# A change to a kernel

A Trainium2 kernel in raw Bass. Each change is traced through the code before it is run; then its result is given, and at the end why.

## The inputs

From the reference program:

~~~python
kernel_name = 'mk_decoder_preln_d4_seqx_r8_53f82c'
~~~

The reference program's inputs, by name, type and shape:

~~~text
x: float32 [16, 128, 128]
ctx_1024: float32 [16, 128, 128]
mask_Bx1xSxS2_bk1: bool [16, 1, 128, 128]
mask_SxS2_ik0: int32 [128, 128]
L0_attn_Wq: float32 [128, 128]
L0_attn_Wk: float32 [128, 128]
L0_attn_Wv: float32 [128, 128]
L0_attn_Wp: float32 [128, 128]
L0_attn_pos_emb_k: float32 [256, 8]
L0_xattn_Wq: float32 [128, 128]
L0_xattn_Wk: float32 [128, 128]
L0_xattn_Wv: float32 [128, 128]
L0_ffn_w_gate: float32 [512, 128]
L0_ffn_w_up: float32 [512, 128]
L0_ffn_w_down: float32 [128, 512]
L1_attn_Wq: float32 [128, 16, 64]
L1_attn_bq: float32 [16, 64]
L1_attn_Wk: float32 [128, 16, 64]
L1_attn_bk: float32 [16, 64]
L1_attn_Wv: float32 [128, 16, 64]
L1_attn_bv: float32 [16, 64]
L1_attn_Wo: float32 [16, 64, 128]
L1_attn_bo: float32 [128]
L1_attn_gamma: float32 [128]
L1_attn_beta: float32 [128]
L1_xattn_Wq: float32 [128, 128]
L1_xattn_bq: float32 [128]
L1_xattn_Wk: float32 [128, 128]
L1_xattn_bk: float32 [128]
L1_xattn_Wv: float32 [128, 128]
L1_xattn_bv: float32 [128]
L1_xattn_Wo: float32 [128, 128]
L1_xattn_bo: float32 [128]
L1_ffn_w1: float32 [512, 128]
L1_ffn_b1: float32 [512]
L1_ffn_w2: float32 [128, 512]
L1_ffn_b2: float32 [128]
L2_attn_Wq: float32 [128, 128]
L2_attn_Wk: float32 [128, 128]
L2_attn_Wv: float32 [128, 128]
L2_attn_Wbeta: float32 [8, 128]
L2_attn_bbeta: float32 [8]
L2_attn_Walpha: float32 [8, 128]
L2_attn_balpha: float32 [8]
L2_attn_Wo: float32 [128, 128]
L2_attn_bo: float32 [128]
L2_xattn_Wq: float32 [128, 128]
L2_xattn_bq: float32 [128]
L2_xattn_Wk: float32 [128, 128]
L2_xattn_bk: float32 [128]
L2_xattn_Wv: float32 [128, 128]
L2_xattn_bv: float32 [128]
L2_xattn_Wo: float32 [128, 128]
L2_xattn_bo: float32 [128]
L2_ffn_router_w: float32 [8, 128]
L2_ffn_router_bias: float32 [8]
L2_ffn_sw1: float32 [128, 256]
L2_ffn_sw3: float32 [128, 256]
L2_ffn_sw2: float32 [256, 128]
L2_ffn_ew1: float32 [8, 128, 128]
L2_ffn_ew2: float32 [8, 128, 128]
L3_attn_Wq: float32 [128, 128]
L3_attn_bq: float32 [128]
L3_attn_Wk: float32 [128, 128]
L3_attn_bk: float32 [128]
L3_attn_Wv: float32 [128, 128]
L3_attn_bv: float32 [128]
L3_attn_q_conv: float32 [128, 4]
L3_attn_k_conv: float32 [128, 4]
L3_attn_v_conv: float32 [128, 4]
L3_attn_Wa: float32 [128, 16]
L3_attn_ba: float32 [16]
L3_attn_Wb: float32 [128, 16]
L3_attn_bb: float32 [16]
L3_attn_Wg: float32 [128, 128]
L3_attn_bg: float32 [128]
L3_attn_gn_scale: float32 [128]
L3_attn_gn_bias: float32 [128]
L3_attn_Wo: float32 [128, 128]
L3_attn_bo: float32 [128]
L3_xattn_Wq: float32 [128, 128]
L3_xattn_bq: float32 [128]
L3_xattn_Wk: float32 [128, 128]
L3_xattn_bk: float32 [128]
L3_xattn_Wv: float32 [128, 128]
L3_xattn_bv: float32 [128]
L3_xattn_Wo: float32 [128, 128]
L3_xattn_bo: float32 [128]
L3_ffn_router_w: float32 [8, 128]
L3_ffn_router_b: float32 [8]
L3_ffn_w1: float32 [8, 128, 512]
L3_ffn_b1: float32 [8, 512]
L3_ffn_w2: float32 [8, 512, 128]
L3_ffn_b2: float32 [8, 128]
L3_ffn_gamma: float32 [128]
L3_ffn_beta: float32 [128]
~~~

## The kernel

This version passes the check below. Parts that the changes do not touch are left out, as marked.

~~~python
from contextlib import ExitStack
import numpy as np
import concourse.bass as bass
from concourse import mybir
F32 = mybir.dt.float32
BF16 = mybir.dt.bfloat16
I32 = mybir.dt.int32
U8 = mybir.dt.uint8
ALU = mybir.AluOpType
ACT = mybir.ActivationFunctionType
AX_X = mybir.AxisListType.X
P = 128
B = 16
GB = 4
GROUPS = B // GB
T = GB * P
H = 16
HD = 8
STRIP = 32
HG = 4
# ... lines 21 to 24 left out
SMALL = ("L0a",)
CROSS3 = ("L0x", "L1x", "L2x")
HALVES = 8
CROSS = ("L0x", "L1x", "L2x", "L3x")
PHASES = ("L0a", "L0x", "L0f", "L1a", "L1x", "L1f", "L2a", "L2x", "L2f", "L3a", "scan", "L3o", "L3x", "L3f")
# ... lines 30 to 37 left out
CHUNK = 16
def sections(parts):
    at, out = 0, {}
# ... lines 41 to 44 left out
W_PARTS = [
    ("L0a", [("q", 512), ("k", 512), ("v", 128), ("o", 128), ("pe", 256)]),
    ("L0x", [("q", 128), ("k", 128), ("v", 128)]),
# ... lines 48 to 52 left out
    ("L2x", [("q", 128), ("k", 128), ("v", 128), ("o", 128)]),
    ("L2f", [("sw1", 256), ("sw3", 256), ("sw2", 256), ("router", 8), ("ew1", 1024), ("ew2", 1024)]),
    ("L3a", [("q", 128), ("k", 128), ("v", 128), ("g", 128), ("a", 16), ("b", 16), ("o", 128)]),
    ("L3x", [("q", 128), ("k", 128), ("v", 128), ("o", 128)]),
    ("L3f", [("w1", 512), ("w2", 512)]),
]
W_AT, W_ALL = sections([(f"{p}.{n}", w) for p, parts in W_PARTS for n, w in parts])
# ... lines 60 to 66 stand in the diff
    + [("L3x.bq", 1), ("L3x.bk", 1), ("L3f.b1", 4)])
R_AT, R_ALL = sections([
    ("L1a.bv", 1024), ("L1a.bo", 128), ("L1a.gamma", 128), ("L1a.beta", 128),
    ("L1x.bv", 128), ("L1x.bo", 128), ("L1f.b1", 512), ("L1f.b2", 128),
    ("L2a.gates", 16), ("L2a.bo", 128), ("L2x.bv", 128), ("L2x.bo", 128), ("L2f.bias", 8),
    ("L3a.bo", 128), ("L3x.bv", 128), ("L3x.bo", 128),
    ("L3f.b2", 128), ("L3f.gamma", 128), ("L3f.beta", 128), ("rank", 8)])
K_AT, K_ALL = sections([("ident", P), ("tri", P), ("cos", P), ("sin", P), ("heads", P)])
class Signal:
    def __init__(self, sem, per, phases, pre):
        self.sem, self.per, self.before = sem, per, {}
        total = 0
        for phase in phases:
            total += pre.get(phase, 0)
            self.before[phase] = total
            total += per.get(phase, 0) * passes(phase)
    def at(self, phase, it, k=0):
        return it * self.per[phase] + (self.before[phase] + k + 1)
def passes(phase):
    return P // (2 * CHUNK) if phase == "scan" else GROUPS
def decoder(nc, x, ctx_t, mask1, mask3, w_all, cols, rows, consts, out, phases=PHASES):
    with ExitStack() as stack:
        def sb(name, shape, dt=F32):
            return stack.enter_context(nc.sbuf_tensor(name, shape, dt))
        def sem(name):
            return stack.enter_context(nc.semaphore(name))
        def signal(name, per, pre={}):
            return Signal(sem(name), per, phases, pre)
        def tile(ap, n=GB):
            return ap.rearrange("p (b d) -> p b d", b=n)
# ... lines 97 to 101 left out
        XN = sb("XN", [P, GB, P])
        XNT = sb("XNT", [P, T])
        CTX = sb("CTX", [P, T])
        QK = sb("QK", [P, 2 * HG, T])
        QT = QK[:, 0:HG, :]
        KT = QK[:, HG:2 * HG, :]
        VE2 = sb("VE2", [P, 2, GB, H, HD + 1])
# ... lines 109 to 116 left out
        RD = sb("RD", [P, 64])
        ST = sb("ST", [P, GB, 6])
        MV = sb("MV", [P, GB, 2])
        VEPS = sb("VEPS", [P, 2, GB])
        RSTD = sb("RSTD", [P, 2, GB])
# ... lines 122 to 134 left out
        SS = sb("SS", [P, 2, GB])
        AM = sb("AM", [P, 2, GB])
        QS = sb("QS", [P, 2, GB])
        DQ = sb("DQ", [P, 4, GB])
        WSC = sb("WSC", [P, 3, 3])
        SG = sb("SG", [P, 8, GB * 16])
        BIG = sb("BIG", [P, 16384])
# ... lines 142 to 149 left out
        KN = BIG[:, 0:1024].rearrange("p (n t) -> p n t", n=2)
        QN = BIG[:, 1024:2048].rearrange("p (n t) -> p n t", n=2)
        KM = BIG[:, 2048:6144].rearrange("p (n i r t) -> p n i r t", n=2, i=GB, r=4)
# ... lines 153 to 158 left out
        HID = BIG[:, 10240:12288].rearrange("p (b n) -> p b n", b=GB)
# ... lines 160 to 162 left out
        ACC = BIG[:, 2048:2560].rearrange("p (b d) -> p b d", b=GB)
# ... lines 164 to 166 left out
        TAPS = BIG[:, 5120:6656].rearrange("p (m n t) -> p m n t", m=3, n=4)
        GT = QT.rearrange("p g t -> p (g t)")
        SQ = BIG[:, 0:2048].rearrange("p (f t) -> p f t", f=16)
        SK = BIG[:, 2048:4096].rearrange("p (f t) -> p f t", f=16)
# ... lines 171 to 174 left out
        SAB = BIG[:, 8704:8960].rearrange("p (h t) -> p h t", h=2)
        HIST = W[:, 6208:10304].rearrange("p (c t f e) -> p c t f e", c=2, t=CHUNK, f=16)
# ... lines 177 to 180 left out
        SKK = BIG[:, 14336:16384].rearrange("p (f t) -> p f t", f=16)
# ... lines 182 to 187 left out
        PSA = stack.enter_context(nc.psum_tensor("PSA", [P, 8, T], F32))
        PS = [PSA[:, n, :] for n in range(8)]
        scratch = {n: nc.dram_tensor(f"scratch_{n}", (B, P, P), F32, kind="Internal").ap() for n in "qkvo"}
        scratch.update({n: nc.dram_tensor(f"scratch_{n}", (B, H, P), F32, kind="Internal").ap() for n in "ab"})
        def w(name, lo=0, width=None):
            at, full = W_AT[name]
            return W[:, at + lo:at + lo + (full if width is None else width)]
        def col(name, k=0, parts=P):
            return COLS[0:parts, C_AT[name][0] + k:C_AT[name][0] + k + 1]
# ... lines 197 to 215 left out
        cross = lambda n: each(CROSS3, n)
# ... lines 217 to 232 left out
        xqt_psum = signal("xqt_psum", each(BIT))
        xqt_ready = signal("xqt_ready", each(BIT))
        other_stats = {"L1a": 1, "L3f": 1, "L1f": 2}
        stats_ready = signal("stats_ready", other_stats)
        rstd_ready = signal("rstd_ready", other_stats)
        k_psum = signal("k_psum", {**each(SMALL, HG), "L1a": 8, **cross(1)})
        q_psum = signal("q_psum", {**each(SMALL, HG), "L1a": 8, **cross(1)})
        v_psum = signal("v_psum", {**each(SMALL), "L1a": 8, **cross(1)})
        k_ready = signal("k_ready", {"L0a": HG, "L1a": 16, "L2a": 4, **cross(1)})
        km_ready = signal("km_ready", cross(1))
        q_ready = signal("q_ready", {**each(SMALL, HG), "L1a": 8, **cross(1)})
        v_ready = signal("v_ready", {**each(SMALL), "L1a": 8, **cross(1)})
        units = {**each(attention, GB * HG), **cross(HALVES)}
        units2 = {**units, "L2a": GB * 2}
        quarters = {**units, **cross(2 * HALVES)}
        s1_psum = signal("s1_psum", units)
        max_taken = signal("max_taken", units)
        shifted = signal("shifted", units)
        exp_ready = signal("exp_ready", units)
        t_psum = signal("t_psum", quarters)
# ... lines 253 to 258 left out
        y_psum = signal("y_psum", {**each([p for p in PHASES if p not in ("scan", "L3a", "L0x")]), "L1a": GB})
        y_taken = signal("y_taken", {"L1a": GB}, {"L1a": 1})
        x_updated = signal("x_updated", each([p for p in PHASES if p not in ("scan", "L3a")]), {phases[0]: 1})
# ... lines 262 to 269 left out
        some_diag = signal("some_diag", {"L0x": 1})
        some_psum = signal("some_psum", {"L0x": 1})
        some_ready = signal("some_ready", {"L0x": 1})
# ... lines 273 to 334 left out
        def kd_zeroed(p):
            return sum(q in run[1:run.index(p) + 1] for q in ("L0f", "L1f"))
# ... lines 337 to 344 left out
        def _(sp):
# ... lines 346 to 348 left out
            for n, (p, parts) in enumerate(W_PARTS):
                if p == "L1a":
                    if "L0x" in run:
                        sp.dma_start(CTX[:], ctx_t[:, 0:T]).then_inc(ctx_loaded.sem, 16)
                    if "L0a" in run:
                        sp.wait_ge(x_updated.sem, x_updated.before["L0a"] + GROUPS)
# ... lines 355 to 362 left out
            for p in run:
                if p in CROSS:
                    with sp.Fori(1 if p == "L0x" else 0, GROUPS) as it:
                        used = proj_psum if p == "L3x" else v_psum
                        sp.wait_ge(used.sem, used.at(p, it, -1))
                        sp.dma_start(CTX[:], ctx_t[:, bass.ds(it * T, T)]).then_inc(ctx_loaded.sem, 16)
# ... lines 369 to 378 left out
                if p == "scan":
                    sp.wait_ge(stored.sem, stored.before["L3a"] + 80 * GROUPS)
# ... lines 381 to 388 left out
            if final not in ("L3a", "scan"):
                sp.wait_ge(x_updated.sem, x_updated.before[final] + GROUPS)
# ... lines 391 to 393 left out
        def _(pool):
# ... lines 395 to 399 left out
            def ln_root(p, it):
                pool.wait_ge(ln_stats.sem, ln_stats.at(p, it))
                pool.tensor_tensor(RSTD[:, 0, :], VEPS[:, 0, :], HALF[:], ALU.pow).then_inc(ln_rstd.sem, 1)
            def masked_keys(p, new):
                pool.wait_ge(k_ready.sem, k_ready.at(p, new))
                for r in range(4):
                    ins = pool.tensor_scalar(KM[:, new % 2, :, r, :], tile(KN[:, new % 2, :]), col("lane", r), None, ALU.mult)
                ins.then_inc(km_ready.sem, 1)
# ... lines 408 to 410 left out
            for p in run:
# ... lines 412 to 414 left out
                if p not in LN_PHASES:
                    continue
                if p in ("L0f", "L1f") and p != run[0]:
                    pool.wait_ge(x_updated.sem, x_updated.before[p])
                    pool.memset(BIG[:, 0:8192], 0.0).then_inc(kd_zero, 1)
                if p == "L1a":
                    if p != run[0]:
                        pool.wait_ge(x_updated.sem, x_updated.before["L1a"])
                    pool.memset(V1[:, :, :, 64:65], 1.0).then_inc(setup_pool, 1)
                if p in before_loop:
                    ln_root(p, BEFORE_LOOP)
                if p == "L0a":
                    pool.wait_ge(masks_loaded, 32)
# ... lines 428 to 437 stand in the diff
                    with pool.Fori(0, GROUPS - 1) as it:
                        ln_root(p, it)
                        root(p, it, 1)
                        root(p, it + 1, 0)
                    ln_root(p, GROUPS - 1)
                    root(p, GROUPS - 1, 1)
                    continue
                with pool.Fori(0, GROUPS) as it:
                    ln_root(p, it)
# ... lines 447 to 449 left out
        def _(pe):
# ... lines 451 to 480 left out
            def product_v(p, it, u):
# ... lines 482 to 488 left out
                elif g == 0 and i == 0:
                    pe.wait_ge(x_updated.sem, x_updated.at(p, it, -1))
# ... lines 491 to 527 left out
            def keys(p, g):
                pe.matmul(PS[K_BANK[g]], w(f"{p}.k", g * P, P), XNT[:], start=True, stop=True).then_inc(k_psum.sem, 1)
            def values(p):
                for i in range(GB):
                    mm = pe.matmul(PS[V_BANK][:, tok(i)], XNT[:, tok(i)], w(f"{p}.v"), start=True, stop=True)
                mm.then_inc(v_psum.sem, 1)
            def queries(p, new, g):
                if g:
                    pe.wait_ge(k_ready.sem, k_ready.at(p, new, g * k_ready.per[p] // HG - 1))
                pe.matmul(PS[Q_BANK[g]], w(f"{p}.q", g * P, P), XNT[:], start=True, stop=True).then_inc(q_psum.sem, 1)
            def small_first(p):
                pe.wait_ge(xnt_ready.sem, xnt_ready.at(p, -1))
                for g in range(HG):
                    keys(p, g)
                values(p)
                for g in range(HG):
                    queries(p, 0, g)
            def small(p, it, more):
                def fill(u):
                    if u == UNITS - 2:
                        pe.wait_ge(xnt_ready.sem, xnt_ready.at(p, it))
                        keys(p, 0)
                        keys(p, 1)
                    if u == UNITS - 1:
                        keys(p, 2)
                pe.wait_ge(v_ready.sem, v_ready.at(p, it))
                pe.wait_ge(k_ready.sem, k_ready.at(p, it, k_ready.per[p] - 1))
# ... lines 555 to 570 left out
                if more:
                    pe.wait_ge(xnt_ready.sem, xnt_ready.at(p, it))
                    keys(p, 3)
                    values(p)
# ... lines 575 to 583 left out
            def cross_attention(p):
                freed = None
                def misc():
                    if freed:
                        pe.wait_ge(freed[0].sem, freed[1])
                    return PS[7]
                def project_keys(new, bank):
                    pe.wait_ge(ctx_loaded.sem, ctx_loaded.at(p, new, 15))
                    pe.matmul(bank, w(f"{p}.k"), CTX[:], start=True, stop=True).then_inc(k_psum.sem, 1)
                def project_queries(new, bank):
                    pe.wait_ge(xnt_ready.sem, xnt_ready.at(p, new - 1))
                    pe.matmul(bank, w(f"{p}.q"), XNT[:], start=True, stop=True).then_inc(q_psum.sem, 1)
                def project_values(new, bank):
                    for i in range(GB):
                        mm = pe.matmul(bank[:, tok(i)], CTX[:, tok(i)], w(f"{p}.v"), start=True, stop=True)
                    mm.then_inc(v_psum.sem, 1)
                def next_xnt(event, bank):
                    pe.wait_ge(xn_ready.sem, xn_ready.at(p, event))
                    for i in range(GB):
                        mm = pe.transpose(bank[:, tok(i)], XN[:, i, :], ident)
                    mm.then_inc(xnt_psum.sem, 1)
                def scores(m):
                    it, e = m // HALVES, m % HALVES
                    i, h = e // 2, e % 2
# ... lines 608 to 613 stand in the diff
                    if p == "L1x":
                        for n in range(2):
                            pe.matmul(tile(banks[n]), NEGI[:], mid(MKB[:, it * GB + i, :]), start=True, stop=False, skip_group_check=True)
                    for n in range(2):
                        r = strip_of(2 * h + n)
                        mm = pe.matmul(banks[n], QN[r, it % 2, tok(i)], KM[r, it % 2, i].rearrange("p r t -> p (r t)"),
                                       start=p != "L1x", stop=True, skip_group_check=True)
# ... lines 621 to 629 left out
                def product(m):
                    it, n, h = m // HALVES, m // 2, m % 2
                    if m % HALVES == 0:
                        pe.wait_ge(v_ready.sem, v_ready.at(p, it))
                    if h == 0 and n:
                        pe.wait_ge(ov_ready.sem, ov_ready.at(p, 0, n - 1))
                    for c in range(2):
                        pe.wait_ge(p_ready.sem, p_ready.at(p, 0, 2 * m + c))
                        for j in range(4):
                            mm = pe.matmul(PS[6][STRIP * j:STRIP * j + HD + 1, tok(2 * h + c)], VE2[:, it % 2, n % GB, 8 * h + 4 * c + j, :],
                                           PT[:, m % 2, c, tok(j)], start=True, stop=True)
                    mm.then_inc(pv_done.sem, 1)
                def values_back(n):
                    bank = misc()
                    pe.wait_ge(ov_ready.sem, ov_ready.at(p, 0, n))
                    for c in range(4):
                        mm = pe.transpose(bank[:, tok(c)], OVS[:, n % 2, tok(c)], ident)
                    mm.then_inc(ov_psum.sem, 1)
                    return on_ready, on_ready.at(p, 0, n)
# ... lines 649 to 652 left out
                        mm = pe.transpose(bank[:, tok(i)], ON[:, i, :], ident)
                    mm.then_inc(ot_psum.sem, 1)
                    return ot_ready, ot_ready.at(p, it)
                def project(it):
                    bank = misc()
                    for i in range(GB):
                        mm = pe.matmul(bank[:, tok(i)], OT[:, tok(i)], w(f"{p}.o"), start=True, stop=True)
                    mm.then_inc(y_psum.sem, 1)
# ... lines 661 to 667 stand in the diff
                for m in range(GROUPS * HALVES):
                    it, e = m // HALVES, m % HALVES
                    more = it + 1 < GROUPS
                    if m + 3 < GROUPS * HALVES:
                        scores(m + 3)
                    if e == 1 and more:
                        project_keys(it + 1, misc())
                        freed = k_ready, k_ready.at(p, it + 1)
                    if e == 3 and more:
                        project_queries(it + 1, misc())
                        freed = q_ready, q_ready.at(p, it + 1)
# ... lines 679 to 688 stand in the diff
                        freed = xnt_ready, xnt_ready.at(p, 0)
                    if e == 1 and it and p != "L0x":
                        freed = outputs(it - 1)
                    if e == 3 and it and p != "L0x":
                        freed = project(it - 1)
                    if e == 5 and p == "L0x":
                        bank = misc()
                        pe.wait_ge(some_diag.sem, some_diag.at(p, it))
                        pe.matmul(bank, ONESB[:], DIAG, start=True, stop=True).then_inc(some_psum.sem, 1)
                        freed = some_ready, some_ready.at(p, it)
                    if e == 7 and more:
                        next_xnt(it + 1, misc())
                        freed = xnt_ready, xnt_ready.at(p, it + 1)
                freed = values_back(GROUPS * GB - 1)
                if p != "L0x":
                    freed = outputs(GROUPS - 1)
                    project(GROUPS - 1)
            def l1_attention(p, it):
                pe.wait_ge(y_taken.sem, y_taken.at(p, it, -1))
                pe.wait_ge(xnt_ready.sem, xnt_ready.at(p, it - 1))
                for c in range(8):
# ... lines 710 to 712 left out
                    if c >= 4:
                        pe.wait_ge(k_ready.sem, k_ready.at(p, it, 2 * (c - 4) + 1))
                    pe.matmul(PS[4 + c % 4], w("L1a.k", c * P, P), XNT[:], start=True, stop=True).then_inc(k_psum.sem, 1)
                for c in range(8):
                    if c < 4:
                        pe.wait_ge(q_ready.sem, q_ready.at(p, it, 4 + c))
                    else:
                        pe.wait_ge(v_ready.sem, v_ready.at(p, it, c - 4))
                    pe.matmul(PS[c % 4], XNT[:, tok(c // 2)], w("L1a.v", (c % 2) * T, T), start=True, stop=True).then_inc(v_psum.sem, 1)
                pe.wait_ge(k_ready.sem, k_ready.at(p, it, 15))
                pe.wait_ge(v_ready.sem, v_ready.at(p, it, 7))
# ... lines 724 to 738 left out
            def bit_ffn(p, it):
# ... lines 740 to 744 left out
                if p == "L0f":
                    pe.wait_ge(x_updated.sem, x_updated.at(p, it, -1))
# ... lines 747 to 767 left out
            def linear_attention(p, it):
# ... lines 769 to 779 left out
                pe.wait_ge(x_updated.sem, x_updated.at(p, it, -1))
# ... lines 781 to 792 left out
                pe.wait_ge(k_ready.sem, k_ready.at(p, it, 3))
# ... lines 794 to 813 left out
            def experts(p, it):
# ... lines 815 to 819 left out
                pe.wait_ge(x_updated.sem, x_updated.at(p, it, -1))
# ... lines 821 to 846 left out
            def delta_inputs(p, new):
                pe.wait_ge(xnt_ready.sem, xnt_ready.at(p, new - 1))
# ... lines 849 to 851 left out
            def delta_gates(p, new):
# ... lines 853 to 856 left out
            def delta_project(p, it, more):
# ... lines 858 to 864 left out
                head_of = const("heads")[:, 0:P:HD]
# ... lines 866 to 886 left out
            def one_head(p, it):
                pe.wait_ge(xnt_ready.sem, xnt_ready.at(p, it - 1))
                pe.wait_ge(ctx_loaded.sem, ctx_loaded.at(p, it, 15))
                pe.matmul(PS[0], w("L3x.k"), CTX[:], start=True, stop=True)
                for i in range(GB):
                    pe.matmul(PS[2][:, tok(i)], CTX[:, tok(i)], w("L3x.v"), start=True, stop=True)
# ... lines 893 to 908 left out
                pe.wait_ge(x_updated.sem, x_updated.at(p, it, -1))
# ... lines 910 to 912 left out
            def relu_ffn(p, it):
# ... lines 914 to 917 left out
                pe.wait_ge(x_updated.sem, x_updated.at(p, it, -1))
# ... lines 919 to 925 left out
            for p in run:
                if p in W_PHASE:
                    pe.wait_ge(loaded[W_PHASE.index(p)], 16)
                if p == "scan":
                    continue
                if p == "L3a":
                    pe.wait_ge(taps_ready, 1)
                if p in ("L0f", "L1f"):
                    weight_means(quantised.index(p) + 1)
# ... lines 935 to 940 stand in the diff
                if p == "L3a":
                    delta_inputs(p, 0)
                    delta_gates(p, 0)
# ... lines 944 to 952 stand in the diff
                    with pe.Fori(0, GROUPS - 1) as it:
                        small(p, it, True)
                    small(p, GROUPS - 1, False)
                    continue
                with pe.Fori(0, GROUPS) as it:
                    bodies[p](p, it)
        @block.scalar
        def _(act):
            act.wait_ge(inputs_loaded, 48)
            def xnt_next(p, it):
                act.wait_ge(xnt_psum.sem, xnt_psum.at(p, it))
                act.activation(XNT[:], PS[7 if p in CROSS3 and it is not BEFORE_LOOP else XNT_BANK.get(p, 2)], ACT.Copy).then_inc(xnt_ready.sem, 1)
            def exponentials(p, it, scale):
                def exp(u):
                    act.wait_ge(shifted.sem, shifted.at(p, it, u))
                    act.activation(PQ[u % 2], PQ[u % 2], ACT.Exp, scale=scale).then_inc(exp_ready.sem, 1)
                exp(0)
                for u in range(UNITS):
                    if u + 1 < UNITS:
                        exp(u + 1)
# ... lines 973 to 986 left out
            def keys(p, new, g):
                act.wait_ge(k_psum.sem, k_psum.at(p, new, g))
                act.activation(KT[:, g, :], PS[K_BANK[g]], ACT.Identity, bias=col(f"{p}.bk", g)).then_inc(k_ready.sem, 1)
            def small(p, it, more):
                act.wait_ge(q_ready.sem, q_ready.at(p, it, HG - 1))
                for j in range(2):
                    for ins in spread_q(act.copy, j):
                        pass
                    ins.then_inc(qd_ready.sem, 1)
# ... lines 996 to 1003 left out
                exponentials(p, it, float(HD) ** -0.5)
                if more:
                    keys(p, it + 1, 0)
                    keys(p, it + 1, 1)
                act.wait_ge(ot_psum.sem, ot_psum.at(p, it))
                act.activation(OT[:], PS[5], ACT.Copy).then_inc(ot_ready.sem, 1)
                if more:
                    keys(p, it + 1, 2)
                    keys(p, it + 1, 3)
            def cross_attention(p):
                func = ACT.Relu if p == "L0x" else ACT.Identity
                def keys(new, bank):
                    act.wait_ge(k_psum.sem, k_psum.at(p, new))
                    act.activation(KN[:, new % 2, :], bank, func, bias=col(f"{p}.bk")).then_inc(k_ready.sem, 1)
                def queries(new, bank):
                    act.wait_ge(q_psum.sem, q_psum.at(p, new))
                    act.activation(QN[:, new % 2, :], bank, func, bias=col(f"{p}.bq")).then_inc(q_ready.sem, 1)
                def exp(m):
                    act.wait_ge(shifted.sem, shifted.at(p, 0, m))
                    act.activation(PH[:, m % 2, :], PH[:, m % 2, :], ACT.Exp, scale=float(HD) ** -0.5).then_inc(exp_ready.sem, 1)
# ... lines 1024 to 1027 left out
                        act.wait_ge(t_psum.sem, t_psum.at(p, 0, 2 * m + c))
                        act.activation(PT[:, m % 2, c, :], PS[4 + c], ACT.Copy).then_inc(p_ready.sem, 1)
                def outputs(it):
                    act.wait_ge(ot_psum.sem, ot_psum.at(p, it))
                    act.activation(OT[:], PS[7], ACT.Copy).then_inc(ot_ready.sem, 1)
                def values_out(n):
                    act.wait_ge(pv_done.sem, pv_done.at(p, 0, 2 * n + 1))
# ... lines 1035 to 1041 stand in the diff
                for m in range(GROUPS * HALVES):
                    it, e = (m - 1) // HALVES, (m - 1) % HALVES
                    more = it + 1 < GROUPS
                    if m and e == 1 and more:
# ... lines 1046 to 1056 stand in the diff
                        outputs(it - 1)
                    if m and e == 5 and p == "L0x":
                        act.wait_ge(some_psum.sem, some_psum.at(p, it))
                        act.activation(SOME[:, it, :], PS[7], ACT.Copy).then_inc(some_ready.sem, 1)
                    if m and e == 7 and more:
                        xnt_next(p, it + 1)
                values_out(GROUPS * GB - 1)
                if p != "L0x":
                    outputs(GROUPS - 1)
            def l1_attention(p, it):
                for c in range(8):
                    act.wait_ge(k_psum.sem, k_psum.at(p, it, c))
                    for r in range(2):
                        half = slice(64 * r, 64 * r + 64)
                        act.activation(K1[half, c, :, r, :], tile(PS[4 + c % 4][half]), ACT.Identity,
                                       bias=col("L1a.bk", c)[half]).then_inc(k_ready.sem, 1)
                exponentials(p, it, 64.0 ** -0.5)
            def input_squares(p, new):
                act.wait_ge(xn_ready.sem, xn_ready.at(p, new - 1))
                for i in range(GB):
                    ins = act.activation(QK[:, 4 + i, 0:P], XN[:, i, :], ACT.Square, accum_out=SS[:, 0, i:i + 1])
                ins.then_inc(squares_ready.sem, 1)
            def bit_ffn(p, it, more):
# ... lines 1080 to 1083 left out
                for i in range(GB):
                    if p == "L0f":
                        act.wait_ge(h_psum.sem, h_psum.at(p, it, i))
                        act.activation(HID[:, i, :], PS[i], ACT.Silu, scale=DQ[:, 0, i:i + 1]).then_inc(act_ready.sem, 1)
# ... lines 1088 to 1090 left out
                if p == "L1f":
                    act.wait_ge(act_ready.sem, act_ready.at(p, it, GB - 1))
                    for i in range(GB):
                        ins = act.activation(QK[:, i, :], HID[:, i, :], ACT.Square, accum_out=SS[:, 1, i:i + 1])
                    ins.then_inc(squares_ready.sem, 1)
# ... lines 1096 to 1100 left out
            def linear_attention(p, it):
                act.wait_ge(gates_biased.sem, gates_biased.at(p, it))
                act.activation(SG[:, 1, :], SG[:, 0, :], ACT.Exp, scale=-1.0).then_inc(gates_exp.sem, 1)
# ... lines 1104 to 1107 left out
                act.activation(SG[:, 5, 0:32], PS[1][:, 0:32], ACT.Exp, scale=-1.0).then_inc(decay_ready.sem, 1)
                act.wait_ge(proj_ready.sem, proj_ready.at(p, it, 0))
                for j in range(4):
                    r = strip_of(j)
                    act.copy(KD.rearrange("p (i g) j t -> p i g j t", g=HG)[r, :, 0:2, j, :],
                             KT[r, 0:2].rearrange("p g (i t) -> p i g t", i=GB)).then_inc(k_ready.sem, 1)
# ... lines 1114 to 1127 left out
            def delta_project(p, it):
                act.wait_ge(proj_psum.sem, proj_psum.at(p, it, 1))
                act.activation(GT[:, bass.ds(it * T, T)], PS[3], ACT.Silu, bias=col("L3a.bg"))
# ... lines 1131 to 1137 left out
                for m, n in enumerate("ab"):
                    act.activation(PR[0:H, m, :], PS[4 + m][0:H, :], ACT.Sigmoid, bias=col(f"L3a.b{n}", 0, H)
                                   ).then_inc(ab_ready.sem, 1)
            def one_head(p, it):
                act.wait_ge(proj_psum.sem, proj_psum.at(p, it))
                act.activation(KT[:, 0, :], PS[0], ACT.Identity, bias=col("L3x.bk"))
                act.activation(QT[:, 0, :], PS[1], ACT.Identity, bias=col("L3x.bq")).then_inc(kq_ready.sem, 1)
# ... lines 1145 to 1151 left out
            def relu_ffn(p, it):
                for c in range(4):
                    act.wait_ge(h_psum.sem, h_psum.at(p, it, c))
                    act.activation(HIDT[:, c, :], PS[c], ACT.Relu, bias=col("L3f.b1", c)).then_inc(act_ready.sem, 1)
# ... lines 1156 to 1158 left out
            def chunk_inputs(it, c):
                act.copy(SP9[:, c, :, :, HD], chunk_of(SV, it, c))
# ... lines 1161 to 1169 left out
            for p in run:
# ... lines 1171 to 1185 left out
                if p in SMALL:
                    for g in range(HG):
                        keys(p, 0, g)
# ... lines 1189 to 1191 left out
                if p in CROSS3:
                    cross_attention(p)
# ... lines 1194 to 1203 left out
        def _(dve):
# ... lines 1205 to 1210 left out
            dve.nop().then_inc(x_updated.sem, 1)
# ... lines 1212 to 1223 left out
            def next_normed(p, it):
# ... lines 1225 to 1230 left out
                for i in range(GB):
                    ins = dve.tensor_scalar(XN[:, i, :], seq(next_group(it), i), MV[:, i, 0:1], RSTD[:, 0, i:i + 1],
                                            ALU.subtract, ALU.mult)
                ins.then_inc(xn_ready.sem, 1)
            def add_to_x(p, it, y, bias=None):
                if bias is not None:
                    dve.tensor_tensor(tile(TMP[:]), y, mid(bias), ALU.add)
                    dve.drain()
                    y = tile(TMP[:])
                dve.tensor_tensor(seqs(it), seqs(it), y, ALU.add).then_inc(x_updated.sem, 1)
# ... lines 1241 to 1250 left out
            def normalise(p, it, i):
# ... lines 1252 to 1254 left out
                dve.reciprocal(rd, o[:, :, HD])
                dve.drain()
                dve.tensor_tensor(ON[:, i, :].rearrange("p (h d) -> p h d", h=H), o[:, :, 0:HD], last(rd, HD),
# ... lines 1258 to 1283 left out
            def values(p, new):
                dve.wait_ge(v_psum.sem, v_psum.at(p, new))
                dve.tensor_copy(VE[:, :, :, 0:HD], PS[V_BANK].rearrange("p (b h d) -> p b h d", b=GB, h=H)).then_inc(v_ready.sem, 1)
            def queries(p, new, g):
                dve.wait_ge(q_psum.sem, q_psum.at(p, new, g))
                dve.tensor_scalar(QT[:, g, :], PS[Q_BANK[g]], col(f"{p}.bq", g), None, ALU.add).then_inc(q_ready.sem, 1)
            def small(p, it, more):
                dve.drain()
                for j in range(2, 4):
                    for ins in spread_q(dve.tensor_copy, j):
                        pass
                    ins.then_inc(qd_ready.sem, 1)
# ... lines 1296 to 1301 left out
                if more:
                    values(p, it + 1)
# ... lines 1304 to 1310 left out
            def cross_attention(p):
                def values(new, bank):
                    dve.wait_ge(v_psum.sem, v_psum.at(p, new))
                    dst = VE2[:, new % 2, :, :, 0:HD]
                    src = bank.rearrange("p (b h d) -> p b h d", b=GB, h=H)
                    if p == "L0x":
                        ins = dve.tensor_scalar(dst, src, 0.0, None, ALU.max)
                    else:
                        for i in range(GB):
                            ins = dve.tensor_tensor(dst[:, i], src[:, i], row(f"{p}.bv").rearrange("p (h d) -> p h d", h=H), ALU.add)
                    ins.then_inc(v_ready.sem, 1)
                def queries(new, bank):
                    dve.wait_ge(q_psum.sem, q_psum.at(p, new))
                    dve.scalar_tensor_tensor(QN[:, new % 2, :], bank, col("L1x.bq"), SOME[:, new, :], ALU.add, ALU.mult
# ... lines 1325 to 1334 left out
                def normalise(n):
# ... lines 1336 to 1339 left out
                    dve.reciprocal(rd, o[:, :, HD])
                    dve.drain()
                    if i == 0 and it and p != "L0x":
                        dve.wait_ge(ot_psum.sem, ot_psum.at(p, it - 1))
                    dve.tensor_tensor(ON[:, i, :].rearrange("p (h d) -> p h d", h=H), o[:, :, 0:HD], last(rd, HD),
                                      ALU.mult).then_inc(on_ready.sem, 1)
                    if i == GB - 1 and p == "L0x":
# ... lines 1347 to 1349 left out
                    dve.wait_ge(y_psum.sem, y_psum.at(p, it))
                    add_to_x(p, it, tile(PS[7]), row(f"{p}.bo"))
                def some_kept(it):
                    dve.tensor_reduce(FULL[:, 0, :], MKB[:, it * GB:(it + 1) * GB, :], AX_X, ALU.min)
                    dve.drain()
                    dve.tensor_scalar(FULL[:, 1, :], FULL[:, 0, :], -1.0, 1.0, ALU.mult, ALU.add)
                    dve.drain()
# ... lines 1357 to 1372 stand in the diff
                    if e == 2 and p == "L0x":
                        if it == 0:
                            dve.wait_ge(mask_ready, 1)
                        some_kept(it)
                    if e == 5 and p == "L1x" and more:
                        queries(it + 1, PS[7])
                    if e == 5 and it and p != "L0x":
# ... lines 1380 to 1382 left out
                    if e == 7 and more:
                        values(it + 1, PS[7])
# ... lines 1385 to 1388 left out
                if p != "L0x":
                    update(GROUPS - 1)
            def residual(p, it, bias):
                dve.drain()
                dve.tensor_tensor(tile(RES[:]), XN[:], mid(bias), ALU.add)
            def l1_attention(p, it):
                residual(p, it, row("L1a.bo"))
                for c in range(8):
                    dve.wait_ge(q_psum.sem, q_psum.at(p, it, c))
                    dve.tensor_scalar(Q1[:, c, :], PS[c % 4], col("L1a.bq", c), None, ALU.add).then_inc(q_ready.sem, 1)
                for c in range(8):
                    dve.wait_ge(v_psum.sem, v_psum.at(p, it, c))
                    i, h8 = c // 2, 8 * (c % 2)
                    dve.tensor_tensor(V1[:, i, h8:h8 + 8, 0:64], PS[c % 4].rearrange("p (h d) -> p h d", h=8),
                                      row("L1a.bv")[:, h8 * 64:h8 * 64 + 512].rearrange("p (h d) -> p h d", h=8),
                                      ALU.add).then_inc(v_ready.sem, 1)
# ... lines 1405 to 1457 left out
            def quantise_weights(p, value):
                dve.wait_ge(loaded[W_PHASE.index(p)], 16)
# ... lines 1460 to 1476 left out
            def quantise_input(p, new):
                dve.drain()
                magnitudes(XN[:], 0, slice(0, GB))
                factors(p, new, 0, P)
                for ins in rounded(XN, 0):
                    pass
                ins.then_inc(xq_ready.sem, 1)
                for m in range(2):
                    ins = dve.tensor_scalar(DQ[:, m, :], AM[:, 0, :], WSC[:, 1, m:m + 1], 1.0 / 127.0, ALU.mult, ALU.mult)
                if p == "L0f":
                    ins.then_inc(dq_ready.sem, 1)
                dve.drain()
            def bit_ffn(p, it, more):
# ... lines 1490 to 1503 left out
                for ins in rounded(HID, 1):
                    ins.then_inc(hq_ready.sem, 1)
# ... lines 1506 to 1511 left out
                for i in range(GB):
                    if p == "L0f":
                        ins = dve.scalar_tensor_tensor(seq(it, i), PS[4][:, tok(i)], DQ[:, 2, i:i + 1], seq(it, i), ALU.mult, ALU.add)
                    else:
                        dve.scalar_tensor_tensor(TMP[:, tok(i)], PS[4][:, tok(i)], DQ[:, 2, i:i + 1], row("L1f.b2"), ALU.mult, ALU.add)
                if p == "L0f":
                    ins.then_inc(x_updated.sem, 1)
# ... lines 1519 to 1574 left out
            def experts(p, it):
# ... lines 1576 to 1582 left out
                dve.tensor_tensor(sel, s, mid(row("L2f.bias")), ALU.add)
# ... lines 1584 to 1621 left out
                for e in range(8):
                    dve.wait_ge(expert_psum.sem, expert_psum.at(p, it, e))
                    for i in range(GB):
                        ins = dve.scalar_tensor_tensor(ACC[:, i, :], PS[2 + e % 2][:, tok(i)], SG[:, 3, 8 * i + e:8 * i + e + 1],
                                                       ACC[:, i, :], ALU.mult, ALU.add)
                    ins.then_inc(expert_used.sem, 1)
# ... lines 1628 to 1630 left out
            def delta_project(p, it):
                next_moments(p, it)
                dve.wait_ge(proj_psum.sem, proj_psum.at(p, it))
                for m, n in enumerate("qkv"):
                    dve.tensor_scalar(XP[:, m, :, 3:3 + P], tile(PS[m]), col(f"L3a.b{n}"), None, ALU.add).then_inc(xp_ready.sem, 1)
# ... lines 1636 to 1645 left out
                for m, t in enumerate((TMP, TMP2)):
                    ins = dve.tensor_copy(t[:].rearrange("p (b h d) -> p b h d", b=GB, h=H),
                                          last(NORM.rearrange("p (b m h) -> p b m h", b=GB, m=2)[:, :, m], HD))
                ins.then_inc(norm_inverse.sem, 1)
                dve.wait_ge(inverse_psum.sem, inverse_psum.at(p, it))
                dve.tensor_tensor(CV[:, 0:2, :], CV[:, 0:2, :], PSA[:, 6:8, :], ALU.mult).then_inc(store_ready.sem, 1)
            def scan():
# ... lines 1653 to 1658 left out
                for h in range(2):
                    ins = dve.scalar_tensor_tensor(SKK[:, 8 * h:8 * h + 8, :], SK[:, 8 * h:8 * h + 8, :], -1.0, mid(SAB[:, h, :], 8),
                                                   ALU.mult, ALU.mult)
                ins.then_inc(scan_inputs, 1)
                with dve.Fori(0, passes("scan")) as it:
                    step_op = lambda n, op, h: scan_step.at("scan", it, 8 * n + 2 * op + h)
                    rows_of = lambda h: slice(HD * h, HD * h + HD)
                    def chunk_outputs(c):
# ... lines 1667 to 1669 left out
                        queries = CK[:, c, 2].rearrange("p t (h e) -> p (t h) e", h=2).unsqueeze(2).to_broadcast([P, 2 * CHUNK, HD, HD])
# ... lines 1671 to 1674 left out
                    for n in range(2 * CHUNK):
                        c, t = n // CHUNK, n % CHUNK
                        before = HIST[:, (n - 1) // CHUNK % 2, (n - 1) % CHUNK]
                        key = lambda m, h: CK[:, c, m, t, rows_of(h)].unsqueeze(1).to_broadcast([P, HD, HD])
                        if t == 0:
                            dve.wait_ge(chunk_ready.sem, chunk_ready.at("scan", it, c))
                        for h in range(2):
                            if n:
                                dve.wait_ge(scan_step.sem, step_op(n - 1, 3, h))
                            dve.tensor_tensor(SP9[:, c, t, rows_of(h), 0:HD], before[:, rows_of(h)], key(1, h), ALU.mult
# ... lines 1685 to 1688 left out
                        for h in range(2):
                            dve.wait_ge(scan_step.sem, step_op(n, 1, h))
                            dve.tensor_tensor(ST2[:, rows_of(h)], last(SU[:, rows_of(h)], HD), key(0, h), ALU.mult
                                              ).then_inc(scan_step.sem, 1)
                        for h in range(2):
                            dve.wait_ge(scan_step.sem, step_op(n, 2, h))
                            dve.scalar_tensor_tensor(HIST[:, c, t, rows_of(h)], before[:, rows_of(h)], CA[:, c, t, h:h + 1],
# ... lines 1696 to 1704 left out
                dve.tensor_scalar(RD[:, 0:2], RD[:, 0:2], 1.0 / (P * HD), None, ALU.mult)
                dve.drain()
                dve.tensor_tensor(RD[:, 4:6], RD[:, 0:2], RD[:, 0:2], ALU.mult)
                dve.tensor_scalar(RD[:, 2:4], RD[:, 2:4], 1.0 / (P * HD), 1e-5, ALU.mult, ALU.add)
# ... lines 1709 to 1711 left out
                for h in range(2):
                    ins = dve.tensor_scalar(both[:, h], both[:, h], RD[:, h:h + 1], RD[:, 8 + h:9 + h], ALU.subtract, ALU.mult)
                ins.then_inc(scan_done, 1)
            def delta_out(p, it):
                dve.tensor_scalar(TMP[:], YT[:, bass.ds(it * T, T)], col("L3a.scale"), col("L3a.bias"), ALU.mult, ALU.add)
# ... lines 1717 to 1754 left out
            for n, p in enumerate(run):
                if p == "scan":
                    scan()
                    continue
                if p in ("L0f", "L1f"):
                    quantise_weights(p, quantised.index(p) + 1)
# ... lines 1761 to 1764 left out
                if p == "L3a":
                    for m, n in enumerate("qkv"):
                        for tap in range(4):
                            ins = dve.tensor_scalar(TAPS[:, m, tap, :], ident, col(f"L3a.conv{n}", tap), None, ALU.mult)
                    ins.then_inc(taps_ready, 1)
# ... lines 1770 to 1783 left out
                if p in BIT:
# ... lines 1785 to 1788 left out
                    continue
                if p in CROSS3:
                    cross_attention(p)
                    continue
                if p in SMALL:
                    values(p, 0)
# ... lines 1795 to 1799 left out
                    continue
                with dve.Fori(0, GROUPS) as it:
                    bodies[p](p, it)
def strips(a, heads=16, width=HD):
    a = a.reshape(*a.shape[:-1], heads, width)
    out = np.zeros((*a.shape[:-1], STRIP), a.dtype)
    out[..., :width] = a
    return out.reshape(*a.shape[:-2], heads * STRIP)
def chunks(a):
    n = a.shape[0] // P
    return a.reshape(n, P, a.shape[1]).transpose(1, 0, 2).reshape(P, -1)
def neighbours(a):
    return a.reshape(a.shape[0], -1, 2)[:, :, ::-1].reshape(a.shape)
def tables():
    k = np.zeros((P, K_ALL), np.float32)
    def put(name, a):
        k[:, K_AT[name][0]:K_AT[name][0] + P] = a
    put("ident", np.eye(P))
    put("tri", np.triu(np.ones((P, P))))
    half = 8
    inv = (1.0 / 10000.0 ** (np.arange(half, dtype=np.float32) / np.float32(half))).astype(np.float32)
    freqs = (np.arange(P, dtype=np.float32)[:, None] * inv[None, :]).astype(np.float32)
    cos, sin = np.zeros((P, P), np.float32), np.zeros((P, P), np.float32)
    for r in range(P):
        d = r % STRIP
        if d < 16:
            cos[r] = np.cos(freqs[:, d // 2])
            sin[r] = np.sin(freqs[:, d // 2]) * (-1.0 if d % 2 == 0 else 1.0)
    put("cos", cos)
    put("sin", sin)
    put("heads", np.kron(np.eye(H), np.ones((HD, HD))))
    return k
def lay_out(inp):
    a = {k: np.asarray(v) for k, v in inp.items()}
    parts = {}
    parts["L0a.q"], parts["L0a.k"], parts["L0a.v"] = strips(a["L0_attn_Wq"].T), strips(a["L0_attn_Wk"].T), a["L0_attn_Wv"].T
    for n in "qkv":
        parts[f"L0x.{n}"], parts[f"L1x.{n}"], parts[f"L2x.{n}"] = a[f"L0_xattn_W{n}"].T, a[f"L1_xattn_W{n}"].T, a[f"L2_xattn_W{n}"]
    parts["L0a.o"] = a["L0_attn_Wp"].T
    table = np.zeros((4, STRIP, 2 * P), np.float32)
    for r in range(4):
        table[r, :HD, :] = a["L0_attn_pos_emb_k"][(np.arange(2 * P) - (P - 1) - r) % (2 * P)].T
    parts["L0a.pe"] = table.reshape(P, 2 * P)
    parts["L0f.gate"], parts["L0f.up"] = a["L0_ffn_w_gate"].T, a["L0_ffn_w_up"].T
    parts["L0f.down"] = chunks(a["L0_ffn_w_down"].T)
    for n in "qkv":
        parts[f"L1a.{n}"] = a[f"L1_attn_W{n}"].reshape(P, 1024)
    parts["L1a.o"] = chunks(a["L1_attn_Wo"].reshape(1024, P))
# ... lines 1848 to 1853 left out
    parts["L2a.gates"] = np.concatenate([a["L2_attn_Wbeta"].T, a["L2_attn_Walpha"].T], 1)
# ... lines 1855 to 1857 left out
    for n in ("ew1", "ew2"):
        parts[f"L2f.{n}"] = a[f"L2_ffn_{n}"].transpose(1, 0, 2).reshape(P, -1)
# ... lines 1860 to 1862 left out
        parts[f"L3x.{n}"] = a[f"L3_xattn_W{n}"]
    parts["L3f.w1"], parts["L3f.w2"] = a["L3_ffn_w1"][0], chunks(a["L3_ffn_w2"][0])
    w = np.concatenate([parts[n] for n in W_AT], 1)
    c = {}
    for p in SMALL:
        for n in "qk":
            c[f"{p}.b{n}"] = np.zeros((P, HG), np.float32)
# ... lines 1870 to 1875 stand in the diff
        c[f"L3x.b{n}"] = a[f"L3_xattn_b{n}"][:, None]
    for n in "qkvg":
        c[f"L3a.b{n}"] = a[f"L3_attn_b{n}"][:, None]
    c["L3a.scale"], c["L3a.bias"] = a["L3_attn_gn_scale"][:, None], a["L3_attn_gn_bias"][:, None]
    for n in "ab":
        c[f"L3a.b{n}"] = np.concatenate([a[f"L3_attn_b{n}"], np.zeros(P - H, np.float32)])[:, None]
    for n in "qkv":
        c[f"L3a.conv{n}"] = a[f"L3_attn_{n}_conv"]
    c["L3f.b1"] = a["L3_ffn_b1"][0].reshape(4, P).T
    cols = np.concatenate([c[n] for n in C_AT], 1)
    r = {"L1a.bv": a["L1_attn_bv"], "L2a.gates": np.concatenate([a["L2_attn_bbeta"], a["L2_attn_balpha"]]),
         "L2f.bias": a["L2_ffn_router_bias"], "L1f.b1": a["L1_ffn_b1"], "L1f.b2": a["L1_ffn_b2"],
         "L3f.b2": a["L3_ffn_b2"][0], "rank": np.arange(8, 0, -1, dtype=np.float32)}
# ... lines 1889 to 1893 left out
    rows = np.concatenate([r[n].reshape(-1) for n in R_AT])[None, :]
    return {"x": a["x"], "ctx_t": a["ctx_1024"].transpose(2, 0, 1).reshape(P, B * P),
# ... lines 1896 to 1901 left out
def kernel(**inputs):
    import concourse.bacc as bacc
    from concourse.bass_utils import run_bass_kernel_spmd
    arrays = {n: np.ascontiguousarray(a) for n, a in lay_out(inputs).items()}
# ... lines 1906 to 1909 left out
~~~

## The check

Each version is built for the chip and then run in the instruction-level simulator with its race detector on. The run must end, and the outputs must be finite and agree with the reference within bounds. A version can fail by a data race, a semaphore race, a deadlock, NaN or inf, wrong values, a read of memory that it has not written, or a refusal by the build. The simulator fills memory that was never written with NaN and refuses most reads of bytes that still belong to an earlier tile. The race detector takes semaphore waits and drains, with what follows from them, as order. Queue order serves between TensorE's matmuls and transposes, except in the row-tile case below; on another engine it does not order a compute instruction's write after an earlier compute instruction's read, whatever the distance. It also counts as data races, when nothing orders them, two engines on one PSUM bank and 32-partition quadrant, reads included; two matmuls from different row tiles of one tiling mode into one bank and quadrant; and two Pool instructions in which different Q7 cores both read or both write the same 16 partitions, the cores being counted from each operand's start partition. A wait on an engine's compute instruction covers its earlier compute instructions. Most reads of SBUF or PSUM bytes last written under another tensor's name are refused, padding included.

## Change 1, to the kernel above

~~~diff
--- before.py
+++ after.py
@@ -60,7 +60,7 @@
 W_PHASE = [p for p, _ in W_PARTS]
 C_AT, C_ALL = sections(
     [(f"{p}.{n}", HG) for p in SMALL for n in ("bq", "bk")]
-    + [(f"{p}.{n}", 1) for p in CROSS3 for n in ("bq", "bk")] + [("lane", 4)]
+    + [(f"{p}.{n}", 1) for p in CROSS3 for n in ("bq", "bk")] + [(f"{p}.bklane", 4) for p in CROSS3] + [("lane", 4)]
     + [("L1a.bq", 8), ("L1a.bk", 8)]
     + [(f"L3a.{n}", 1) for n in ("bq", "bk", "bv", "bg", "scale", "bias", "ba", "bb")]
     + [(f"L3a.conv{n}", 4) for n in "qkv"]
@@ -428,10 +428,9 @@
                     pool.tensor_copy(MKB[:], MASK1[:]).then_inc(mask_ready, 1)
                 if p in CROSS3:
                     ln_root(p, 0)
-                    for new in range(GROUPS):
+                    for new in range(1, GROUPS):
                         masked_keys(p, new)
-                        if new:
-                            ln_root(p, new)
+                        ln_root(p, new)
                     continue
                 if p == "L1f":
                     root(p, 0, 0)
@@ -608,6 +607,8 @@
                     if e == 0:
                         pe.wait_ge(q_ready.sem, q_ready.at(p, it))
                         pe.wait_ge(km_ready.sem, km_ready.at(p, it))
+                    if m == 0:
+                        pe.wait_ge(k_ready.sem, k_ready.at(p, 0))
                     if m >= 2:
                         pe.wait_ge(shifted.sem, shifted.at(p, 0, m - 2))
                     banks = [PS[2 * (m % 2) + n] for n in range(2)]
@@ -661,7 +662,9 @@
                     return x_updated, x_updated.at(p, it)
                 project_keys(0, PS[4])
                 project_queries(0, PS[5])
-                project_values(0, PS[6])
+                project_values(0, PS[7])
+                freed = v_ready, v_ready.at(p, 0)
+                pe.wait_ge(x_updated.sem, x_updated.before[p])
                 for m in range(3):
                     scores(m)
                 transposes(0)
@@ -679,10 +682,10 @@
                     if e == 5 and more:
                         project_values(it + 1, misc())
                         freed = v_ready, v_ready.at(p, it + 1)
+                    if e % 2 == 0 and m:
+                        freed = values_back(m // 2 - 1)
                     if m + 1 < GROUPS * HALVES:
                         transposes(m + 1)
-                    if e % 2 == 0 and m:
-                        freed = values_back(m // 2 - 1)
                     product(m)
                     if e == 1 and it == 0:
                         next_xnt(0, misc())
@@ -935,6 +938,9 @@
                     pe.wait_ge(wq_ready, quantised.index(p) + 1)
                 if p == "L1a":
                     pe.wait_ge(setup_pool, 2)
+                if p in CROSS3:
+                    cross_attention(p)
+                    continue
                 pe.wait_ge(x_updated.sem, x_updated.before[p])
                 if p in before_loop_t:
                     transpose_next(p, BEFORE_LOOP)
@@ -944,9 +950,6 @@
                     with pe.Fori(0, GROUPS - 1) as it:
                         delta_project(p, it, True)
                     delta_project(p, GROUPS - 1, False)
-                    continue
-                if p in CROSS3:
-                    cross_attention(p)
                     continue
                 if p in SMALL:
                     small_first(p)
@@ -1035,7 +1038,10 @@
                     if n >= 2:
                         act.wait_ge(ov_psum.sem, ov_psum.at(p, 0, n - 2))
                     act.activation(OVS[:, n % 2, :], PS[6], ACT.Copy).then_inc(ov_ready.sem, 1)
-                keys(0, PS[4])
+                act.wait_ge(k_psum.sem, k_psum.at(p, 0))
+                for r in range(2):
+                    ins = act.activation(KM[:, 0, :, r, :], tile(PS[4]), func, scale=col("lane", r), bias=col(f"{p}.bklane", r))
+                ins.then_inc(k_ready.sem, 1)
                 if p != "L1x":
                     queries(0, PS[5])
                 exp(0)
@@ -1046,11 +1052,11 @@
                         keys(it + 1, PS[7])
                     if m and e == 3 and more and p != "L1x":
                         queries(it + 1, PS[7])
-                    if m + 1 < GROUPS * HALVES:
-                        exp(m + 1)
                     copies(m)
                     if m and m % 2 == 0:
                         values_out(m // 2 - 1)
+                    if m + 1 < GROUPS * HALVES:
+                        exp(m + 1)
                     if m and e == 1 and it == 0:
                         xnt_next(p, 0)
                     if m and e == 1 and it and p != "L0x":
@@ -1357,16 +1363,23 @@
                     if it:
                         dve.wait_ge(some_psum.sem, some_psum.at(p, it - 1))
                     dve.tensor_tensor(tile(DIAG), mid(ident), last(FULL[:, 1, :], P), ALU.mult).then_inc(some_diag.sem, 1)
+                dve.wait_ge(k_psum.sem, k_psum.at(p, 0))
+                for r in range(2, 4):
+                    if p == "L0x":
+                        ins = dve.tensor_scalar(KM[:, 0, :, r, :], tile(PS[4]), 0.0, col("lane", r), ALU.max, ALU.mult)
+                    else:
+                        ins = dve.tensor_scalar(KM[:, 0, :, r, :], tile(PS[4]), col(f"{p}.bk"), col("lane", r), ALU.add, ALU.mult)
+                ins.then_inc(km_ready.sem, 1)
                 if p == "L1x":
                     dve.wait_ge(some_ready.sem, some_ready.at("L0x", GROUPS - 1))
                     queries(0, PS[5])
-                values(0, PS[6])
+                values(0, PS[7])
                 next_moments(p, 0)
                 for u in range(GROUPS * HALVES):
                     it, e = u // HALVES, u % HALVES
                     more = it + 1 < GROUPS
                     softmax_inputs(u)
-                    if u == 0:
+                    if u == 1:
                         next_normed(p, 0)
                     if u >= 4 and u % 2 == 0:
                         normalise(u // 2 - 2)
@@ -1870,6 +1883,7 @@
     for p in CROSS3:
         for n in "qk":
             c[f"{p}.b{n}"] = (a[f"{p[:2]}_xattn_b{n}"] if p != "L0x" else np.zeros(P, np.float32))[:, None]
+        c[f"{p}.bklane"] = c[f"{p}.bk"] * (np.arange(P)[:, None] // HD % 4 == np.arange(4)[None, :])
     c["lane"] = (np.arange(P)[:, None] // HD % 4 == np.arange(4)[None, :]).astype(np.float32)
     for n in "qk":
         c[f"L1a.b{n}"] = a[f"L1_attn_b{n}"].reshape(8, P).T
~~~

### Trace

1. The hunks, in order.
- `C_AT`: adds a 4-column section `{p}.bklane` for each phase of `CROSS3` to `COLS`.
- Pool: `masked_keys(p, new)` now runs for `new` = 1..3 only. Its group-0 write of `KM` and its group-0 increment of `km_ready` are gone.
- PE `scores`: at `m == 0` adds a wait on `k_ready.at(p, 0)`.
- PE prologue: `project_values(0, ...)` moves from `PS[6]` to `PS[7]`, `freed` starts as `v_ready`, and the `x_updated.before[p]` wait follows the three projections.
- PE loop: `values_back` moves ahead of `transposes(m + 1)`.
- PE phase loop, two hunks: the `CROSS3` call moves above `pe.wait_ge(x_updated.sem, x_updated.before[p])` and above `transpose_next(p, BEFORE_LOOP)`.
- ACT prologue: `keys(0, PS[4])` becomes two activations from `PS[4]` into `KM[:, 0, :, r, :]`, r = 0, 1, then `k_ready`.
- ACT loop: `exp(m + 1)` moves behind `copies(m)` and `values_out`.
- DVE prologue: two `tensor_scalar` from `PS[4]` into `KM[:, 0, :, r, :]`, r = 2, 3, then `km_ready`; `values(0, PS[7])`; `next_normed(p, 0)` at `u == 1`.
- `lay_out`: fills `bklane` as `bk` times the lane mask.

2. The new columns. `c[f"{p}.bk"]` is (128, 1) and the mask is (128, 4), so `bklane` is (128, 4), as `(f"{p}.bklane", 4)` declares. `cols` is concatenated in `C_AT` order, so offsets follow. The growth is 12 floats, 48 bytes a partition. The declaration and load of `COLS` are left out.

3. Legality and value of the new operands. The activation reads one PSUM input, `tile(PS[4])` of shape [128, 4, 128], writes `KM[:, 0, :, r, :]` of the same shape, and takes fp32 [128, 1] pointers for scale and bias, which the Trainium skill, page "ScalarE: Activation LUTs", allows. It computes `func(lane*k + lane*bk)`; with `lane` in {0, 1} this equals `lane * func(k + bk)` for both Relu and Identity. The DVE form has one PSUM tensor input and gives `max(k, 0) * lane` for L0x, where `bk` is zero, and `(k + bk) * lane` otherwise. The values agree with the old `keys` followed by `masked_keys`.

4. Semaphore counts. `k_ready` has `cross(1)`: ACT increments once in the prologue and once in each `keys(it + 1, ...)` for groups 1..3, four a phase as before. `km_ready` also gets four: DVE once, Pool three times. Could Pool's increment stand in for DVE's? In L0x, `km_ready.before` is 0; `scores(0)` waits for 1. Pool's first increment needs `k_ready.at(p, 1)`, which needs `project_keys(1, ...)` at m = 1, queued on PE behind the wait in `scores(0)`. So value 1 can come only from DVE, and values 2, 3, 4 only from Pool. The new `m == 0` wait covers ACT's half of `KM`.

5. Who reads `PS[4]` after `project_keys(0, PS[4])`? In L0x, `k_psum.before` is 4 × 4 = 16 from L0a, so the matmul raises it to 17.
- ACT: `act.wait_ge(k_psum.sem, k_psum.at(p, 0))`, value 17, then two activations on `tile(PS[4])`, all 128 partitions.
- DVE: `dve.wait_ge(k_psum.sem, k_psum.at(p, 0))`, value 17, then two `tensor_scalar` on `tile(PS[4])`, all 128 partitions.

`PS[4]` is `PSA[:, 4, :]`, 512 fp32, one 2 KiB bank. Is either reader ordered behind the other? DVE has no wait on `k_ready` between its `k_psum` wait and its reads, and ACT has none on `km_ready`. Could an earlier wait carry the order? ACT's first signal after its reads is `k_ready` value 17; its waiters are PE in `scores(0)` and, at higher values, PE and Pool. DVE's reads come first in its `cross_attention` body, after only the helper definitions, so anything it waited on before belongs to L0a. DVE's first signal after its reads is `km_ready`, which PE alone waits on, and ACT's reads are likewise first in its body. The Trainium skill, page "PSUM — Partial Sum Buffer", states that ScalarE and VectorE on one bank and quadrant collide even when both only read, and the check counts this as a data race. The two pairs of reads are unordered on every schedule, on all four quadrants of bank 4, in L0x, and again in L1x and L2x.

6. Does anything fail ahead of those reads? PE now issues `project_keys(0, PS[4])`, `project_queries(0, PS[5])` and `project_values(0, PS[7])` before the `x_updated.before[p]` wait. For L0x the previous phase ends with `small(p, GROUPS - 1, False)`. ACT reads `PS[5]` there in `act.activation(OT[:], PS[5], ACT.Copy).then_inc(ot_ready.sem, 1)`. The PE lines of `small` that wait on `ot_ready`, and the banks that L0a's last output uses, are left out. Should a reader of bank 4, 5 or 7 remain unordered, it would be a data race too, the same kind as step 5. The ACT and DVE writes into `KM` stand in `BIG[:, 2048:6144]`, fp32 under the name `BIG`; L0a's use of that range is left out.

7. The skipped `transpose_next(p, BEFORE_LOOP)`. It ran only under `p in before_loop_t`, whose definition is left out. `project_queries(0, ...)` waits on `xnt_ready.at(p, -1)`, which equals `xnt_ready.before[p]`. It is PE's second matmul of the phase, after the `k_psum` increment, so even a stall there would not hold back the reads of step 5.

8. Bank 7 in the prologue. DVE reads it in `values(0, PS[7])` after `v_psum`, and increments `v_ready`. The first `misc()` falls at m = 1, `project_keys(1, misc())`, and waits on `freed`, which is `v_ready.at(p, 0)`; that closes the overwrite. `product(0)` writes `PS[6]`, which the prologue no longer touches.

9. The reordered loops. At m = 2, PE runs `values_back(0)`, waiting on `ov_ready` for n = 0, before `transposes(3)`. ACT at m = 2 runs `copies(2)`, which needs `transposes(2)` from PE's m = 1, then `values_out(0)`, which needs `product(1)`, also from m = 1, then `exp(3)`. In PE's m = 1, `transposes(2)` and `product(1)` need `exp(2)` and `copies(1)`, both in ACT's m = 1. No cycle forms. The same holds at m = 16, and at m = 30 with `values_back(14)`, `transposes(31)` and `exp(31)`. The bodies of `transposes` and `softmax_inputs` are left out.

10. `next_normed(p, 0)` at u = 1. PE waits for it in `next_xnt(0, misc())` at the end of m = 1. DVE runs `softmax_inputs(1)` first, fed by `scores(1)` from the prologue. `scores(2)` waits on `shifted` for m = 0, which u = 0 gives. This resolves without a stall.

11. Weighing. The operands look legal, the counts match and no cycle shows in the printed lines. The fault of step 5 is certain: ACT and DVE both read bank 4, released by the same `k_psum` value, with no wait between them, at the start of L0x. The early projections of step 6 are a possible further fault of the same class. The forecast is a failure by data race, a PSUM bank conflict on `PS[4]`.

Verdict before the run: it fails with a data race (chance of passing: 3 in 100).

### Result

The version failed with a data race.

~~~text
PsumBankConflict: PSUM bank conflict (core 0): Activation READ(PSA) and the earlier DVE READ(PSA) both use PSUM bank 4, partitions 0-31, and nothing orders them: the earlier instruction is DVE instruction #318 and engine Activation is only synchronized with DVE instructions through #315.
Prior Instruction I-7853 : DVE TensorScalarPtr out=[dt.float32@BIG_set+2432:[[16384, 128], [512, 4], [1, 128]]] in=[dt.float32@PSA_set+2048:[[4096, 128], [1, 512]], 0, dt.float32@COLS_set+29:[[72, 128], [1, 1]]] op0=AluOpType.max reverse0=False op1=AluOpType.mult reverse1=False apply_transpose=False is_tensor_scalar_addr=False is_scalar_tensor_tensor=False is_tensor_tensor_scan=False negate_second_output=False  update:S[km_ready]++1
Current Instruction I-5866 : ACT Activation wait:S[k_psum]>=17 out=[dt.float32@BIG_set+2048:[[16384, 128], [512, 4], [1, 128]]] in=[dt.float32@PSA_set+2048:[[4096, 128], [1, 512]], dt.float32@COLS_set+14:[[72, 128], [1, 1]], dt.float32@COLS_set+26:[[72, 128], [1, 1]], 0] func=ActivationFunctionType.Relu 
~~~

## Trying a fix

Step 5 found this fault. The message's Activation is the L0x read released at `k_psum` 17. DVE #318 reads PSA+2048, bank 4, with COLS+29, hence `r = 3`. Activation is synchronized only through #315. The readers need an order; `k_ready`, raised after ACT's second read, supplies it.

~~~diff
--- before.py
+++ after.py
@@ -1364,5 +1364,5 @@
                         dve.wait_ge(some_psum.sem, some_psum.at(p, it - 1))
                     dve.tensor_tensor(tile(DIAG), mid(ident), last(FULL[:, 1, :], P), ALU.mult).then_inc(some_diag.sem, 1)
-                dve.wait_ge(k_psum.sem, k_psum.at(p, 0))
+                dve.wait_ge(k_ready.sem, k_ready.at(p, 0))
                 for r in range(2, 4):
                     if p == "L0x":
~~~

DVE now reads bank 4 after both ACT reads, in all three cross phases. ACT needs only `k_psum` there, so no cycle forms, and every count stays. Later `k_ready` increments follow the one counted, on the same engine. The main risk is a second fault that the first hid: an early projection into bank 5 or 7, or an early write of `KM`, against left-out work of the previous phase. A pass is somewhat likelier than not. Chance of passing: 64 in 100.

The patched version passed the check.

The pass confirms that waiting on `k_ready` orders DVE's reads of bank 4 behind both ACT reads; the patched version was not run on a chip. This cures the fault. It gives up the overlap of the two halves of the `KM` write: DVE starts only when ACT has finished. The shared helper covers L0x, L1x and L2x, so no other place needs mending. The second fault that the forecast feared, partly a guess at left-out lines, did not appear.

## Why change 1 failed

The rule is in the check and in the Trainium skill, page "PSUM — Partial Sum Buffer": two engines may not use one bank and quadrant at once, reads included. That page reports status 1004 and wrong read data on trn2, so a run on a chip could end that way, with wrong keys (not run). In the passing kernel only ACT read this result, and Pool built `KM` from `KN` after `k_ready`.

The trace in hindsight. Step 5 decided it, with the right bank, readers and the value 17. Steps 2, 6, 7 and 9 rested partly on left-out lines: the `COLS` load, the tail of `small`, `before_loop_t`, `transposes` and `softmax_inputs`. The failing run already shows that the build accepts the new operands of step 3, and the patched version's pass bears out their values. The possible second fault of step 6 did not show: the patched version keeps the early projections into `PS[4]`, `PS[5]` and `PS[7]`, and the detector reported nothing there. It also keeps the skipped `transpose_next` and the reordered loops of steps 7, 9 and 10, which ran to the end in the simulator.

To carry over. When a change splits the evacuation of one matmul result between ScalarE and VectorE, list each engine's bank and quadrant: a shared wait on the producer's semaphore does not order the two readers against each other. The same list is due wherever any two of TensorE, ScalarE and VectorE use one bank and quadrant, whether they read or write and whichever columns they touch.
